# A change to a kernel

A Trainium2 kernel in raw Bass. Each change is traced through the code before it is run; then its result is given, and at the end why.

## The inputs

From the reference program:

~~~python
kernel_name = 'mk_gnn_preln_d1_gnn_r8_af5081'
_drawn_inputs = setup_inputs
def setup_inputs(seed: int=0):
    np.random.seed(seed)
    _w = jnp.asarray
    def _rec_inputs():
        import jax
        import jax.numpy as jnp
        _gk = jax.random.key(seed)
        x = -0.000202 + 1 * jax.random.normal(jax.random.fold_in(_gk, 1), (12500, 128), jnp.float32)
        src = jax.random.randint(jax.random.fold_in(_gk, 2), (200000,), 0, 12500, jnp.int32)
        dst = jax.random.randint(jax.random.fold_in(_gk, 3), (200000,), 0, 12500, jnp.int32)
        _o = jnp.argsort(dst, stable=True)
        src = src[_o]
        dst = dst[_o]
        return (x, src, dst)
    x, src, dst = _rec_inputs()
    def _L0_gnn_setup():
        import jax, jax.numpy as jnp
        import numpy as np
        N, E, F, H, L = (6250, 75000, 128, 128, 5)
        key = jax.random.key(seed)
        ks = jax.random.split(key, 16)
        s = 1.0 / np.sqrt(H)
        u = lambda k, shape: jax.random.uniform(k, shape, jnp.float32, -s, s)
        return {'x': jax.random.normal(ks[0], (N, F), jnp.float32), 'edge_index': jax.random.randint(ks[1], (2, E), 0, N, jnp.int64), 'enc_w1': u(ks[2], (H, F)), 'enc_b1': u(ks[3], (H,)), 'enc_w2': u(ks[4], (H, H)), 'enc_b2': u(ks[5], (H,)), 'conv_w': u(ks[6], (L, H, H)), 'gru_wih': u(ks[7], (3 * H, H)), 'gru_whh': u(ks[8], (3 * H, H)), 'gru_bih': u(ks[9], (3 * H,)), 'gru_bhh': u(ks[10], (3 * H,)), 'dec_w1': u(ks[11], (H, H)), 'dec_b1': u(ks[12], (H,)), 'dec_w2': u(ks[13], (F, H)), 'dec_b2': u(ks[14], (F,))}
    _L0_gnn_all = _L0_gnn_setup()
    _L0_gnn_in = {k: v for k, v in _L0_gnn_all.items() if k in ('enc_w1', 'enc_b1', 'enc_w2', 'enc_b2', 'conv_w', 'gru_wih', 'gru_whh', 'gru_bih', 'gru_bhh', 'dec_w1', 'dec_b1', 'dec_w2', 'dec_b2')}
    del _L0_gnn_all
    return {'x': x, 'src': src, 'dst': dst, 'L0_gnn_enc_w1': _L0_gnn_in['enc_w1'], 'L0_gnn_enc_b1': _L0_gnn_in['enc_b1'], 'L0_gnn_enc_w2': _L0_gnn_in['enc_w2'], 'L0_gnn_enc_b2': _L0_gnn_in['enc_b2'], 'L0_gnn_conv_w': _L0_gnn_in['conv_w'], 'L0_gnn_gru_wih': _L0_gnn_in['gru_wih'], 'L0_gnn_gru_whh': _L0_gnn_in['gru_whh'], 'L0_gnn_gru_bih': _L0_gnn_in['gru_bih'], 'L0_gnn_gru_bhh': _L0_gnn_in['gru_bhh'], 'L0_gnn_dec_w1': _L0_gnn_in['dec_w1'], 'L0_gnn_dec_b1': _L0_gnn_in['dec_b1'], 'L0_gnn_dec_w2': _L0_gnn_in['dec_w2'], 'L0_gnn_dec_b2': _L0_gnn_in['dec_b2']}
def setup_inputs(seed=0):
    import zlib
    import numpy as np
    out = dict(_drawn_inputs(seed))
    spreads = {}
    factors = {'L0_gnn_enc_w1': 3.444,
     'L0_gnn_enc_b1': 5.835,
     'L0_gnn_enc_w2': 3.867,
     'L0_gnn_enc_b2': 9.198,
     'L0_gnn_conv_w': 4.2,
     'L0_gnn_gru_wih': 2.715,
     'L0_gnn_gru_whh': 21.298,
     'L0_gnn_gru_bih': 200.0,
     'L0_gnn_gru_bhh': 200.0,
     'L0_gnn_dec_b1': 8.0,
     'L0_gnn_dec_b2': 4.985}
    for name, (base, spread) in spreads.items():
        noise = np.random.default_rng([zlib.crc32(name.encode()), seed]).standard_normal(out[name].shape)
        drawn = base * np.exp(spread * noise) if base else spread * noise
        out[name] = jnp.asarray(drawn.astype(out[name].dtype))
    for name, factor in factors.items():
        out[name] = (out[name] * factor).astype(out[name].dtype)
    return out
~~~

## The kernel

This version passes the check below. Parts that the changes do not touch are left out, as marked.

~~~python
from contextlib import ExitStack
import concourse.bass as bass
from concourse import mybir
P = 128
F32 = mybir.dt.float32
F32R = mybir.dt.float32r
BF16 = mybir.dt.bfloat16
FP16 = mybir.dt.float16
U8 = mybir.dt.uint8
U16 = mybir.dt.uint16
I16 = mybir.dt.int16
I32 = mybir.dt.int32
ALU = mybir.AluOpType
ACT = mybir.ActivationFunctionType
AX_X = mybir.AxisListType.X
N_NODES = 12500
N_EDGES = 200000
LAYERS = 5
H = 128
EPS = 1e-5
X_PARTS = 4
CHUNK = 512
J = CHUNK // P
CHUNKS = -(-N_NODES // CHUNK)
LAST = CHUNKS - 1
LAST_J = -(-(N_NODES - LAST * CHUNK) // P)
NODES_PAD = LAST * CHUNK + LAST_J * P
BLOCKS = NODES_PAD // P
TILES = -(-N_EDGES // P)
GT = 8
GROUPS = -(-TILES // GT)
GROUP_NODES = NODES_PAD // GROUPS
TILE_NODES = GROUP_NODES // GT
MARGIN = 64
ROWS = P
SHIFTS = 2 * MARGIN
PLACE = 2 * H
STEPS = CHUNK // GROUP_NODES
ITER_TILES = STEPS * GT
TAIL_GROUPS = GROUPS - LAST * STEPS
SLOTS = 4
TILE_COLS = CHUNKS * ITER_TILES
GROUP_COLS = CHUNKS * STEPS
SUM_COLS = CHUNK - MARGIN + SHIFTS + ROWS
DENSE_CHUNKS = 14
FIRST_DENSE = 12
PIECE = 7
PIECES = BLOCKS // PIECE
UNITS = ((0, 4), (4, 7))
STRIP_UNITS = PIECES * len(UNITS)
RING_UNITS = 2 * len(UNITS)
PORTIONS = PIECES // 2
PORTION = 2 * PIECE
AHEAD, FRONT, LIGHT = 6, 12, 7
FIRST_BUILT, FIRST_STRIP, FIRST_PORTION = 6, 9, 0
SUB = 4
SUBS = DENSE_CHUNKS * CHUNK // SUB
SET = 4
SET_NODES = SET * SUB
CHUNK_SETS = CHUNK // SET_NODES
SETS = DENSE_CHUNKS * CHUNK_SETS
EIGHTH = 64
EIGHTHS = CHUNK // EIGHTH
HALF = EIGHTH // 2
EIGHTH_SETS = EIGHTH // SET_NODES
ALL_EIGHTHS = DENSE_CHUNKS * EIGHTHS
ROW = PIECE * EIGHTH
# ... lines 68 to 74 stand in the diff
WIN_ROWS = N_EDGES // GRAIN + 8
FIRST_COLS = -(-TILE_COLS // P)
KEY_TILES = 3 * DENSE_CHUNKS
KEY_BANKS = -(-KEY_TILES // J)
def cuts(n, parts):
    return [(n * i + parts - 1) // parts for i in range(parts + 1)]
X_AT = cuts(LAST, X_PARTS)
assert GROUP_NODES * GROUPS == NODES_PAD and GROUPS % SLOTS == 0 and STEPS == 2 * SLOTS and TAIL_GROUPS == SLOTS
assert PLACE + ROWS + ROWS // 2 <= CHUNK and 2 * (SUM_COLS - CHUNK) <= CHUNK
assert MARGIN <= GROUP_NODES and TILE_NODES * GT == GROUP_NODES and FIRST_DENSE < DENSE_CHUNKS
assert PIECE * PIECES == BLOCKS and PIECES % 2 == 0 and KEYS <= SET_COLS and KEYS < 2048 and 2 * DENSE_CHUNKS % J == 0
assert LAST % (2 * X_PARTS) == 0 and ALL_EIGHTHS % 2 == 0 and SET == 4
W_FOLD, W_HH, W_ENC1, W_ENC2, W_DEC1, W_DEC2 = 0, 3, 7, 8, 10, 11
W_CONV = (9, 6, 12, 13, 14)
W_BLOCKS = 15
W_LATER = 7
B_ENC1, B_ENC2, B_IH, B_HH, B_DEC1 = 0, 1, 2, 5, 8
B_COLS = 9
R, Z, N = 0, 1, 2
DUMP_ROWS = P
G_STEPS = 11
N_LOADS = 4
N_EDGE_LOADS = 4
N_CONSTS = 13
N_FLAGS = 5
def tiles_of(c, s):
    return min(GT, TILES - (c * STEPS + s) * GT) if isinstance(c, int) else GT
def in_turn(a, b):
    n = len(a) + len(b)
    both = [(len(a) and (2 * i + 1) * n / len(a), True, x) for i, x in enumerate(a)]
    both += [(len(b) and (2 * i + 1) * n / len(b), False, x) for i, x in enumerate(b)]
    return [(first, x) for _, first, x in sorted(both)]
def in_stages(*stages, between=None):
    for number in range(CHUNKS + len(stages) - 1):
        for s in reversed(range(len(stages))):
            chunk = number - s
            if stages[s] and 0 <= chunk <= LAST:
                stages[s](chunk, LAST_J if chunk == LAST else J)
        if between:
            between(number)
def wait(engine, semaphore, value):
    if not isinstance(value, int) or value > 0:
        engine.wait_ge(semaphore, value)
class Stage:
    def __init__(self, layer):
        self.layer = layer
        self.first = layer == 0
        self.dense = FIRST_DENSE if self.first else DENSE_CHUNKS
        self.c0 = self.dense
        self.gathered_chunks = LAST - self.dense
        self.steps = GROUPS - self.dense * STEPS
        self.n_pieces = self.dense * PIECES
        self.end = self.steps - LIGHT
        first, end = (self.c0 - 1, STEPS - 1), (LAST, TAIL_GROUPS - 1)
        self.groups = [divmod(g, STEPS) for g in range(first[0] * STEPS + first[1], end[0] * STEPS + end[1] + 1)]
        self.halves = 2 * (end[0] + 1) - (2 * first[0] + first[1] // SLOTS)
        self.staged = end[0] + 1 - first[0]
        self.moves = LAST - self.c0
        self.old_loads = (CHUNKS, 0) if self.first else (self.dense + 1, self.gathered_chunks)
        earlier = [Stage(n) for n in range(layer)]
        self.v = layer * CHUNKS
        self.group = sum(len(e.groups) for e in earlier) - (first[0] * STEPS + first[1])
        self.half = sum(e.halves for e in earlier) - (2 * first[0] + first[1] // SLOTS)
        self.iteration = sum(e.staged for e in earlier) - first[0]
        self.moved = sum(e.moves for e in earlier)
        self.move0 = self.moved - self.c0
        self.carry0 = self.iteration + first[0] - layer - self.c0 + 1
        self.strips = sum(e.dense for e in earlier)
        self.old = [sum(e.old_loads[i] for e in earlier) for i in range(2)]
        self.tiles_before = [sum(tiles_of(c, s) for e in earlier for c, s in e.groups if s % SLOTS == slot) for slot in range(SLOTS)]
        self.spread_gru()
    def sets_to(self, step):
        if step < FIRST_BUILT:
            return -(-CHUNK_SETS * (step + 1) // FIRST_BUILT)
        return min(SETS, CHUNK_SETS - (CHUNK_SETS - SETS) * (step + 1 - FIRST_BUILT) // (self.end - FIRST_BUILT))
    def units_to(self, step):
        all_units = self.dense * STRIP_UNITS
        return max(0, min(all_units, -(-all_units * (step + 1 - FIRST_STRIP) // (self.end - FIRST_STRIP))))
    def widened_to(self, step):
        if step < FIRST_STRIP - 1:
            return 0
        return min(self.dense * STRIP_UNITS, self.units_to(step) + len(UNITS))
# ... lines 157 to 163 left out
        before = AHEAD if step < 0 else self.pieces_to(step - 1)
# ... lines 165 to 167 left out
    def spread_gru(self):
        ready = [(self.strip_end(i) + 2, i) for i in range(self.dense)]
        ready += [((d + 1) * STEPS + (2 if d < self.gathered_chunks - 1 else 1), self.dense + d) for d in range(self.gathered_chunks)]
# ... lines 171 to 174 left out
        for i in range(self.dense - 1):
            assert self.gru_at[i] + 1 <= self.strip_end(i + 1)
        assert self.gru_at[LAST - 1] + 3 == self.gru_at[LAST] == self.steps
# ... lines 178 to 180 left out
        if not isinstance(c, int):
            at = self.c0 + 1
            return c * (2 * 16 * GT) + (self.gathered(at, s) - at * 2 * 16 * GT)
        slot = s % SLOTS
        return 16 * (self.tiles_before[slot] + sum(tiles_of(*g) for g in self.groups if g <= (c, s) and g[1] % SLOTS == slot))
    def bank_of(self, i):
        return i % 2 if 0 < self.layer < LAYERS - 1 else 0
    def bank_free(self, i):
        if i == 0:
            return self.strips - (self.layer > 1)
        return self.strips + i - (0 < self.layer < LAYERS - 1)
    def agg_bank(self, s):
        return 0 if self.first else s % 2
    def number_of(self, chunk):
        return self.order.index(chunk)
    def late_portions(self):
        return list(range((self.dense - 2) * J // PORTION, (self.dense * J - 1) // PORTION + 1))
    def piece(self, i, p):
        if not self.first and isinstance(i, int) and i == 0:
            late = Stage(self.layer - 1).late_portions() + [PORTIONS - 1]
            order = [portion for portion in range(PORTIONS) if portion not in late] + late
            return 2 * order[p // 2] + p % 2
        return p
    def unit(self, i, p, u):
        return (i + self.strips) * STRIP_UNITS + (p * len(UNITS) + u)
    def pieces_loaded(self, i, p):
        return (i + self.strips) * (16 * PIECES // 2) + 16 * (p // 2 + 1)
    def old_loaded(self, d, kind):
        return d * 16 + 16 * (self.old[kind] + 1)
def gnn(nc, x, src, dst, dst_next, firsts, group_firsts, dst_rows, windows, weights, biases, dec_b2, out):
    table = [nc.dram_tensor(f"table{i}", (NODES_PAD, 2 * H), F32, kind="Internal").ap() for i in range(2)]
    folded = nc.dram_tensor("folded", (LAYERS, P, 3 * H), F32, kind="Internal").ap()
    states = nc.dram_tensor("states", (CHUNKS, P, CHUNK), F32, kind="Internal").ap()
    adjacency = nc.dram_tensor("adjacency", (DENSE_CHUNKS, P, PIECES, EIGHTHS * ROW), U8, kind="Internal").ap()
    keys = nc.dram_tensor("keys", (P, 3 * SUBS), F32, kind="Internal").ap()
    sums = nc.dram_tensor("sums", (NODES_PAD + DUMP_ROWS, H), F32, kind="Internal").ap()
    def chunk_rows(rows, c, j):
        if j == J:
            return rows[0:LAST * CHUNK, :].rearrange("(c j p) f -> c p j f", p=P, j=J)[c, :, :, :]
        return rows[LAST * CHUNK:NODES_PAD, :].rearrange("(j p) f -> p j f", p=P)
    def by_tile(tile, j, f=H):
        return tile[:, 0:j * f].rearrange("p (j f) -> p j f", f=f)
    ctx = ExitStack()
    with ctx:
        def sb(name, shape, dt=F32):
            return ctx.enter_context(nc.sbuf_tensor(name, shape, dt))
        def ps(name):
            return ctx.enter_context(nc.psum_tensor(name, [P, CHUNK], F32))
        def sem(name):
            return ctx.enter_context(nc.semaphore(name))
        w = sb("w", [P, W_BLOCKS * H])
        b = sb("b", [P, B_COLS])
        b_rz = sb("b_rz", [P, 2])
        b2_all = sb("b2_all", [P, H])
        ones_all = sb("ones_all", [P, P])
        ones_bf = sb("ones_bf", [P, 1], BF16)
        identity = sb("identity", [P, P])
        src_all = sb("src_all", [P, TILE_COLS], I16)
        dst_rel = sb("dst_rel", [P, TILE_COLS], BF16)
        numbers = sb("numbers", [P, ROWS], BF16)
        starts = sb("starts", [P, GROUP_COLS], I32)
        flags = sb("flags", [P, N_FLAGS])
        n_outside = sb("n_outside", [1, 1], I32)
        src_stage = sb("src_stage", [P, ITER_TILES], I32)
        dst_stage = sb("dst_stage", [P, ITER_TILES])
        rows = sb("rows", [P, H])
        running = sb("running", [P, SUM_COLS])
        chunk_sum = sb("chunk_sum", [P, CHUNK])
        strip_sum = sb("strip_sum", [P, CHUNK])
        h_old = [sb("h_old0", [P, CHUNK]), sb("h_old1", [P, CHUNK])]
        gate_r = sb("gate_r", [P, CHUNK])
        gate_z = sb("gate_z", [P, CHUNK])
        gate_n = sb("gate_n", [P, CHUNK])
        diff = sb("diff", [P, CHUNK])
        h_new = sb("h_new", [P, CHUNK])
        pre_n = gate_r
        table_stage = sb("table_stage", [P, J * 2 * H])
        by_half = table_stage[:, :].bitcast(F32R).rearrange("p (j i f) -> p j i f", i=2, f=H)
        first_states = [h_new, chunk_sum]
        relu_h, decT = gate_n, diff
        out_stage = table_stage[:, 0:CHUNK]
        x_stage = table_stage[:, CHUNK:2 * CHUNK]
        x_norm, xT, encT = gate_r, gate_z, gate_n
        early_room = ExitStack()
        room = early_room.enter_context(nc.sbuf_tensor("room", [P, ROOM + HOT_ROOM], F32))
        early_room.close()
        parts = sb("parts", [P, BLOCKS, 2, H], F32R)
        counts = sb("counts", [P, 2, PIECE, CHUNK], F32R)
        raw = sb("raw", [P, 2, EIGHTHS, ROW], U8)
        messages = sb("messages", [P, SLOTS, GT, 2, H], F32R)
        selection = sb("selection", [P, 2, GT, ROWS], F32R)
        taken = [0]
        def carve(elements, dt=F32, size=4):
            at = taken[0]
            taken[0] += (elements * size + 3) // 4
            assert taken[0] <= ROOM
            piece = room[:, at:taken[0]]
            return piece if dt is F32 else piece.bitcast(dt)
        first_room = carve(NODES_PAD + DUMP_ROWS)
        x_rows = first_room[:, 0:NODES_PAD]
        zeros = first_room
        dst_f = carve(TILE_COLS)
        stats = carve(BLOCKS * 6).rearrange("p (k s) -> p k s", s=6)
        mean, rstd, ln_a, ln_b = (carve(BLOCKS) for _ in range(4))
        first_i = carve(FIRST_COLS, I32)
        first_f = carve(FIRST_COLS)
        limit_i = carve(DENSE_CHUNKS, I32)
        limit = carve(DENSE_CHUNKS)
        tile_f = carve(DENSE_CHUNKS)
        tile_i = carve(DENSE_CHUNKS, I32)
        start_f = carve(DENSE_CHUNKS)
        start_i = carve(DENSE_CHUNKS, I32)
        grain_i = carve(DENSE_CHUNKS, I32)
        b2_row = carve(H)[0:1, :]
        lower = carve(P)
        dump_i = carve(1, I32)
        dump = carve(1)
        tile_src = carve(1, I32)
        tile_dst = carve(1)
        tile_row = carve(1)
        tile_dup = carve(1)
        tile_index = carve(1, I32)
        tile_diag, tile_equal, tile_before, tile_messages, tile_sums = (carve(P) for _ in range(5))
        tile_halves = carve(2 * H)
        sum_rows = carve(CHUNK)
        cols_i = carve(ROWS, I32)
        group_firsts_i = carve(GROUP_COLS, I32)
        group_first = carve(GROUP_COLS)
        bases_i = carve(GROUP_COLS, I32)
        assert taken[0] <= BUILD_ROOM
        taken[0] = BUILD_ROOM
        edge_keys = carve(3 * SUBS)
        first_stages = [table_stage[:, :], carve(J * 2 * H)]
        assert taken[0] <= BLOCKS * 2 * H
        taken[0] = BLOCKS * 2 * H
        second = taken[0] + PIECE * CHUNK
        eighth_words = BLOCKS * EIGHTH // 4
        eighth_counts = room[:, second:second + 2 * eighth_words].bitcast(U16).rearrange("p (u k d) -> p u k d", u=2, d=HALF)
        eighth_rows = room[:, second:second + 2 * eighth_words].bitcast(U8).rearrange("p (u n e) -> p u n e", u=2, n=PIECES)
        keys_at = second + 2 * eighth_words
        chunk_keys = [room[:, keys_at:keys_at + 3 * KEY_SETS], h_old[1][:, 0:3 * KEY_SETS]]
# ... lines 322 to 329 stand in the diff
        assert hot_words + low_words + KEYS // 2 <= (W_BLOCKS - W_LATER) * H and 3 * KEY_SETS <= CHUNK
        t_low = carve(SUBS)
        start = t_low[:, 0:GROUP_COLS]
        dst_next_all_room = carve(max(TILE_COLS, SUBS), I32)
        dst_next_all = dst_next_all_room[:, 0:TILE_COLS]
        t_key = dst_next_all_room[:, 0:SUBS].bitcast(F32)
        limits_i = carve(SUBS, I32)
        t_in = limits_i.bitcast(F32)
        dst_i_room = carve(max(TILE_COLS, SUBS), I32)
        dst_i = dst_i_room[:, 0:TILE_COLS]
        src_i = carve(TILE_COLS, I32)
        limits = carve(SUBS)
        falls = limits[:, 0:TILE_COLS]
        before_limit = [carve(SUBS, BF16, 2) for _ in range(2)]
        tile_dsts = carve(SUBS, I32)
        edges = carve(2 * SUBS, I32)
        fold_stage = edges[:, 0:LAYERS * 3 * H].bitcast(F32).rearrange("p (l e) -> p l e", l=LAYERS)
        t_u = dst_i_room[:, 0:SUBS].bitcast(F32)
        t_high, t_weight = limits, t_in
        def by_sub(values):
            return values.rearrange("p (k e) -> p k e", e=P)
        first_halves = [stage.bitcast(F32R).rearrange("p (j i f) -> p j i f", i=2, f=H) for stage in first_stages]
        edges_of = edges.rearrange("p (k i e) -> p k i e", i=2, e=P)
        agg0_ps, strip_bank = ps("agg_ps"), ps("strip_ps")
        strip_ps = strip_bank[:, :]
        r_ps, z_ps = ps("r_ps"), ps("z_ps")
        four_ps = ctx.enter_context(nc.psum_tensor("four_ps", [P, 4 * CHUNK], F32))
        spare_ps, hn_ps, table_ps, dec_ps = (four_ps[:, i * CHUNK:(i + 1) * CHUNK] for i in range(4))
        agg_ps = [agg0_ps[:, :], spare_ps]
        placed_ps = [agg[:, PLACE:PLACE + ROWS] for agg in agg_ps]
        cols_ps = [agg[:, CHUNK - ROWS // 2:CHUNK] for agg in agg_ps]
        set_ps = [four_ps[:, i * SET_BANKS * CHUNK:(i + 1) * SET_BANKS * CHUNK].rearrange("p (t c) -> p t c", t=SET)[:, :, 0:KEYS] for i in range(2)]
        tr_ps, enc1_ps, enc2_ps = r_ps, z_ps, hn_ps
        key_ps = [dec_ps, strip_ps]
        fold_ps = [agg_ps[1], strip_ps]
        strip_banks = [strip_ps, dec_ps]
        edges_loaded = sem("edges_loaded")
        fold_sum = sem("fold_sum")
        fold_out = sem("fold_out")
        fold_stored = sem("fold_stored")
        fold_loaded = sem("fold_loaded")
        loaded = sem("loaded")
        x_loaded = [sem(f"x_loaded{i}") for i in range(X_PARTS)]
        consts = sem("consts")
        prep = sem("prep")
        hot_limits = sem("hot_limits")
        limit_sum = sem("limit_sum")
        tiles_found = sem("tiles_found")
        tile_dsts_loaded = sem("tile_dsts_loaded")
        windows_found = sem("windows_found")
        windows_loaded = sem("windows_loaded")
        b2_sum = sem("b2_sum")
        keys_made = sem("keys_made")
        keys_turned = sem("keys_turned")
        keys_out = sem("keys_out")
        keys_stored = sem("keys_stored")
        key_cols_there = sem("key_cols_there")
        keys_loaded = [sem("keys_loaded0"), sem("keys_loaded1")]
        weights_again = sem("weights_again")
        flags_sum = sem("flags_sum")
        n_ready = sem("n_ready")
        ln_var = sem("ln_var")
        ln_std = sem("ln_std")
        normed = sem("normed")
        transposed = sem("transposed")
        xT_ready = sem("xT_ready")
        enc1_done = sem("enc1_done")
        encT_ready = sem("encT_ready")
        enc2_done = sem("enc2_done")
        h0_ready = sem("h0_ready")
        first_tables_stored = [sem("first_tables_stored0"), sem("first_tables_stored1")]
        first_states_stored = [sem("first_states_stored0"), sem("first_states_stored1")]
        src_staged = sem("src_staged")
        turns = [sem(f"{name}_turns") for name in ("pool", "act", "pe", "sp")]
        gathered = [sem(f"gathered{i}") for i in range(SLOTS)]
        dst_staged = sem("dst_staged")
        cols_there = sem("cols_there")
        selected = sem("selected")
        summed = sem("summed")
        combined = sem("combined")
        placed = sem("placed")
        agg_added = sem("agg_added")
        chunk_moved = sem("chunk_moved")
        carried = sem("carried")
# ... lines 414 to 464 left out
        def _(sp):
# ... lines 466 to 528 left out
            def load_keys(c):
                wait(sp, hot, (c - 1) * CHUNK_SETS)
                sp.dma_start(chunk_keys[c % 2].rearrange("p (i s) -> p i s", i=3),
                             keys.rearrange("p (i c s) -> c p i s", i=3, s=KEY_SETS)[c, :, :, :]).then_inc(keys_loaded[c % 2], 16)
            def load_piece(k, i, p):
                wait(sp, expanded, (i + k.strips) * STRIP_UNITS + (p - 2) * len(UNITS) + len(UNITS))
# ... lines 535 to 545 left out
            def next_portion(k, portion):
                if k.layer < LAYERS - 1:
                    sp.wait_ge(unit_used, (k.strips + k.dense - 1) * STRIP_UNITS + (portion + 1) * 2 * len(UNITS))
                    stored = max(k.number_of(c) for c in range(portion * PORTION // J, last_chunk_of(portion) + 1))
                    load_portion(k.layer + 1, portion, stored)
            def next_portions(k, step):
                late = k.late_portions()
                for portion in range(PORTIONS - 1):
                    used = (k.dense - 1) * PIECES + 2 * portion + 2
                    if portion not in late and k.pieces_to(step - 2) < used <= k.pieces_to(step - 1):
                        next_portion(k, portion)
                if step == k.gru_at[k.dense - 1] + 5:
                    for portion in late:
                        next_portion(k, portion)
            def first_layer(k):
                following = Stage(1)
                def load_after(i, p):
                    i, p = divmod(i * PIECES + p + 2, PIECES)
                    if i < k.dense:
                        load_piece(k, i, p)
                    else:
                        load_piece(following, i - k.dense, p)
# ... lines 568 to 585 left out
                def after_unit(n):
                    n += len(UNITS)
                    if n < k.dense * STRIP_UNITS and n % len(UNITS) == len(UNITS) - 1:
# ... lines 589 to 683 left out
        def _(pool):
# ... lines 685 to 692 left out
            const(nc.gpsimd.iota(h_old[0][:, 0:KEYS].bitcast(I32), pattern=[[1, KEYS]], base=1, channel_multiplier=0))
# ... lines 694 to 704 left out
            assert n_consts[0] == N_CONSTS
# ... lines 706 to 758 left out
        def _(act):
# ... lines 760 to 800 left out
                last.then_inc(keys_out, 1)
            def gates(v, j):
                n = j * P
                act.wait_ge(gates_ps, 4 * v + 1)
                wait(act, gru, 5 * v)
                nc.scalar.activation(gate_r[:, 0:n], r_ps[:, 0:n], ACT.Sigmoid, bias=b_rz[:, R:R + 1]).then_inc(gates_rz, 1)
                act.wait_ge(gates_ps, 4 * v + 2)
                nc.scalar.activation(gate_z[:, 0:n], z_ps[:, 0:n], ACT.Sigmoid, bias=b_rz[:, Z:Z + 1]).then_inc(gates_rz, 1)
            def candidate(v, j):
                n = j * P
                act.wait_ge(gru, 5 * v + 2)
                nc.scalar.activation(gate_n[:, 0:n], pre_n[:, 0:n], ACT.Tanh, bias=b[:, B_IH + N:B_IH + N + 1]).then_inc(cand, 1)
            def make_table(v, j, rows=table_ps):
                act.wait_ge(table_sum, v + (CHUNKS + 1))
                act.wait_ge(table_stored, 16 * (v + CHUNKS))
                nc.scalar.activation(by_half[:, 0:j, 0, :], by_tile(rows, j), ACT.Copy).then_inc(table_hi, 1)
            def relu_state(v, n, j):
                act.wait_ge(gru, 5 * v + 5)
                wait(act, dec1_done, n)
                nc.scalar.activation(relu_h[:, 0:j * P], h_new[:, 0:j * P], ACT.Relu).then_inc(relu_ready, 1)
            def relu_first(n, j):
                act.wait_ge(dec1_done, n + 1)
                wait(act, dec2_done, n)
                nc.scalar.activation(decT[:, 0:j * P], table_ps[:, 0:j * P], ACT.Relu, bias=b[:, B_DEC1:B_DEC1 + 1]).then_inc(decT_ready, 1)
            def sigmoid_out(n, j):
                act.wait_ge(dec_biased, n + 1)
                nc.scalar.activation(out_stage[:, 0:j * P], out_stage[:, 0:j * P], ACT.Sigmoid).then_inc(dec_sig, 1)
            def count_edges(m):
                eighth, j = divmod(m, EIGHTH_SETS)
                if j == 0:
                    wait(act, counts_stored[eighth % 2], 16 * (eighth // 2))
                act.wait_ge(built, m + 1)
                nc.scalar.activation(eighth_counts[:, eighth % 2, :, j * SET_NODES // 2:(j + 1) * SET_NODES // 2].rearrange("p k (t d) -> p k t d", t=SET),
                                     set_ps[m % 2].rearrange("p t (k d) -> p k t d", d=SUB // 2), ACT.Copy).then_inc(counts_out, 1)
            def expand_unit(k, i, p, u):
                a, e = UNITS[u]
                unit = k.unit(i, p, u)
                act.wait_ge(raw_loaded[p % 2], k.pieces_loaded(i, p))
                if k.first:
                    wait(act, unit_used, unit - (len(UNITS) - 1))
                else:
                    wait(act, unit_used, unit - (RING_UNITS - 1))
                if k.layer == 1 and i == 0 and u == 0:
                    if p == 0:
                        act.wait_ge(unit_used, k.strips * STRIP_UNITS)
                    if p == 1:
                        act.wait_ge(hot, SETS)
                        for side in range(2):
                            act.wait_ge(counts_stored[side], 16 * ALL_EIGHTHS // 2)
                to = counts[:, 0 if k.first else p % 2, a:e, :].rearrange("p k (q d) -> p k q d", d=EIGHTH)
                nc.scalar.activation(to, raw[:, p % 2, :, a * EIGHTH:e * EIGHTH].rearrange("p q (k d) -> p k q d", d=EIGHTH),
                                     ACT.Copy).then_inc(expanded, 1)
            def expand(k, i, p):
                for u in range(len(UNITS)):
                    expand_unit(k, i, p, u)
            def strip_done(k, i):
                act.wait_ge(unit_used, (i + k.strips + 1) * STRIP_UNITS)
                nc.scalar.activation(strip_sum[:, :], strip_banks[k.bank_of(i)], ACT.Copy).then_inc(strip_out, 1)
            def chunk_step(layer, t, v, n, j):
                last_layer = layer == LAYERS - 1
                if t == 1:
                    gates(v, j)
                if t == 2:
                    candidate(v, j)
                if t == 3 and last_layer:
                    relu_state(v, n, j)
                if t == 4:
                    (relu_first(n, j) if last_layer else make_table(v, j))
                if t == 6 and last_layer:
                    sigmoid_out(n, j)
            def first_layer(k):
                following = Stage(1)
                def gru_steps(step, *now):
                    for chunk, t in k.active(step):
                        n, j = k.order.index(chunk), LAST_J if chunk == LAST else J
                        if t in now and t == 2:
                            gates(n, j)
                        if t in now and t == 3:
                            candidate(n, j)
                        if t in now and t == 4:
                            make_table(n, j, r_ps)
                def unit_after(n):
                    i, m = divmod(n, STRIP_UNITS)
                    if m == 0 and i > 0:
                        strip_done(k, i - 1)
                    n += len(UNITS)
                    if n < k.dense * STRIP_UNITS:
                        i, m = divmod(n, STRIP_UNITS)
                        expand_unit(k, i, *divmod(m, len(UNITS)))
                for step in range(k.steps):
                    gru_steps(step, 2, 3)
                    work = in_turn(range(k.units_to(step - 1), k.units_to(step)), range(k.sets_to(step - 1), k.sets_to(step)))
                    for at, (is_unit, n) in enumerate(work):
                        if at == min(3, len(work) - 1):
                            gru_steps(step, 4)
                        if is_unit:
                            unit_after(n)
                        else:
                            count_edges(n)
                    if not work:
                        gru_steps(step, 4)
                    if step == FIRST_STRIP - 1:
                        expand_unit(k, 0, 0, 0)
                        expand_unit(k, 0, 0, 1)
                    if step >= k.end:
                        for i, p in k.pieces_at(step):
                            expand(following, i - k.dense, p)
                            if p == 0:
                                strip_done(k, k.dense - 1)
                for step in range(k.steps, k.steps + G_LAST):
                    gru_steps(step, 2, 3, 4)
            def layers(k):
                layer = k.layer
                following = None if layer == LAYERS - 1 else Stage(layer + 1)
                def widen(i, p):
                    if i < DENSE_CHUNKS:
                        expand(k, i, p)
                    else:
                        expand(following, 0, p)
                    if p == 0 and i > 0:
                        strip_done(k, i - 1)
                def gru_steps(step):
                    active = k.active(step)
                    for chunk, t in active:
                        if t != 3:
                            chunk_step(layer, t, k.v + k.order.index(chunk), k.order.index(chunk), LAST_J if chunk == LAST else J)
                    for chunk, t in active:
                        if t == 3:
                            chunk_step(layer, t, k.v + k.order.index(chunk), k.order.index(chunk), LAST_J if chunk == LAST else J)
                for i, p in k.pieces_at(-1):
                    widen(i, p)
                for step in range(k.steps):
                    for i, p in k.pieces_at(step):
                        widen(i, p)
                    if not following and step == k.steps - LIGHT:
                        strip_done(k, DENSE_CHUNKS - 1)
                    gru_steps(step)
                for step in range(k.steps, k.steps + G_LAST):
                    gru_steps(step)
            def general():
                def one_chunk(layer, c, j):
                    v = c + layer * CHUNKS
                    gates(v, j)
                    candidate(v, j)
                    if layer < LAYERS - 1:
                        make_table(v, j)
                    else:
                        relu_state(v, c, j)
                        relu_first(c, j)
                        sigmoid_out(c, j)
                for layer in range(LAYERS):
                    one_chunk(layer, 0, J)
                    with act.Fori(1, LAST) as c:
                        one_chunk(layer, c, J)
                    one_chunk(layer, LAST, LAST_J)
            choose(act, general, first_layer, layers)
        @block.vector
        def _(dve):
            n_prep = [0]
            def done(instruction):
                n_prep[0] += 1
                instruction.then_inc(prep, 1)
                dve.wait_ge(prep, n_prep[0])
            def on_each(row, n):
                return row.rearrange("p (t f) -> p t f", t=1).broadcast_to([P, n, row.shape[1]])
            def along(values, n):
                return values.rearrange("p (t f) -> p t f", f=1).broadcast_to([P, values.shape[1], n])
            ops = nc.vector
            dve.wait_ge(edges_loaded, 16 * N_EDGE_LOADS)
            dve.wait_ge(consts, N_CONSTS)
            done(ops.tensor_copy(first_f, first_i))
            done(ops.tensor_copy(limits, limits_i))
            for i in range(FIRST_COLS):
                wait(dve, limit_sum, i - 1)
                ops.tensor_scalar(before_limit[i % 2], limits, first_f[:, i:i + 1], None, ALU.is_gt).then_inc(hot_limits, 1)
            done(ops.tensor_copy(limit, limit_i))
            done(ops.tensor_copy(numbers[:, :], cols_i))
            done(ops.tensor_copy(dump, dump_i))
            dve.wait_ge(limit_sum, FIRST_COLS)
            done(ops.tensor_scalar(tile_f, agg_ps[0][:, 0:DENSE_CHUNKS], -1.0, 0.0, ALU.add, ALU.max))
            ops.tensor_copy(tile_i, tile_f).then_inc(tiles_found, 1)
            def stats_of(c, j):
                for t in range(j):
                    last = ops.bn_stats(stats[:, bass.ds(c * J + t, 1), :].rearrange("p a s -> p (a s)"),
                                        x_rows[:, bass.ds(c * CHUNK + t * H, H)])
                return last
            for i in range(X_PARTS):
                dve.wait_ge(x_loaded[i], 16)
                with dve.Fori(X_AT[i] // 2, X_AT[i + 1] // 2) as pair:
                    stats_of(pair * 2, J)
                    stats_of(pair * 2 + 1, J)
            done(stats_of(LAST, LAST_J))
# ... lines 993 to 1188 left out
            def one_hots(m):
                wait(dve, built, m - HOTS + 1)
                c, at = m // CHUNK_SETS, m % CHUNK_SETS * SET
# ... lines 1192 to 1194 left out
                for t in range(SET):
                    key = of[:, at + t:at + t + 1]
                    weight = of[:, KEY_SETS + at + t:KEY_SETS + at + t + 1]
                    ops.tensor_scalar(key_hot[m % HOTS][:, t, :], key_cols, key, weight, ALU.is_equal, ALU.mult)
                pairs = of[:, 2 * KEY_SETS + at:2 * KEY_SETS + at + SET].bitcast(BF16).rearrange("p (t o f) -> p t o f", o=1, f=2)
                columns = key_cols[:, 0:P].rearrange("p (t o f) -> p t o f", t=1, f=2)
                ops.tensor_tensor(low_hot[m % HOTS].rearrange("p t (o f) -> p t o f", f=2), columns.broadcast_to([P, SET, P // 2, 2]),
                                  pairs.broadcast_to([P, SET, P // 2, 2]), ALU.is_equal).then_inc(hot, 1)
            def first_layer(k):
# ... lines 1204 to 1216 left out
                ops.tensor_copy(key_cols, h_old[0][:, 0:KEYS].bitcast(I32)).then_inc(key_cols_there, 1)
# ... lines 1218 to 1343 left out
        def _(pe):
# ... lines 1345 to 1463 left out
            def build_counts(m):
                pe.wait_ge(hot, m + 1)
                wait(pe, counts_out, m - 1)
                for t in range(SET):
                    last = mm(set_ps[m % 2][:, t, :], low_hot[m % HOTS][:, t, :], key_hot[m % HOTS][:, t, :], start=True, stop=True, skip_group_check=True)
# ... lines 1469 to 1485 left out
            def first_layer(k):
                c0 = k.c0
                following = Stage(1)
                def gru_steps(step, *now):
                    for chunk, t in k.active(step):
# ... lines 1491 to 1493 left out
                        elif chunk < k.dense:
# ... lines 1495 to 1505 left out
                for step in range(k.steps):
# ... lines 1507 to 1511 left out
                    for at, (is_unit, n) in enumerate(work):
                        if at == place_at:
                            place_group(k, c, s)
                        if is_unit:
                            i, m = divmod(n, STRIP_UNITS)
# ... lines 1517 to 1521 left out
                    if step >= k.end:
                        for i, p in k.pieces_at(step):
                            sum_piece(following, i - k.dense, p)
# ... lines 1525 to 1616 left out
HOT_ROOM = SET * KEYS // 2 + SET * P // 2
ROOM = (BLOCKS * 2 * H + 2 * PIECE * CHUNK + 2 * PIECE * CHUNK // 4 + SLOTS * GT * 2 * H + 2 * GT * ROWS)
# ... lines 1619 to 1660 left out
~~~

## The check

Each version is built for the chip and then run in the instruction-level simulator with its race detector on. The run must end, and the outputs must be finite and agree with the reference within bounds. A version can fail by a data race, a semaphore race, a deadlock, NaN or inf, wrong values, a read of memory that it has not written, or a refusal by the build. The simulator fills memory that was never written with NaN and refuses most reads of bytes that still belong to an earlier tile.

## Change 1, to the kernel above

~~~diff
--- before.py
+++ after.py
@@ -68,7 +68,7 @@
 SET_BANKS = SET // 2
 SET_COLS = CHUNK // 2
 G_LAST = 7
-HOTS = 2
+HOTS = 3
 KEYS = BLOCKS * SUB // 2
 KEY_SETS = CHUNK // SUB
 GRAIN = 16
@@ -322,8 +322,10 @@
         assert keys_at + 3 * KEY_SETS <= second + PIECE * CHUNK
         hot_words, low_words = SET * KEYS // 2, SET * P // 2
         w_later = w[:, W_LATER * H:W_BLOCKS * H]
-        key_rooms = [room[:, ROOM:ROOM + hot_words], w_later[:, 0:hot_words]]
-        low_rooms = [room[:, ROOM + hot_words:ROOM + HOT_ROOM], w_later[:, hot_words:hot_words + low_words]]
+        third_hots = sb("third_hots", [P, hot_words + low_words])
+        key_rooms = [room[:, ROOM:ROOM + hot_words], w_later[:, 0:hot_words], third_hots[:, 0:hot_words]]
+        low_rooms = [room[:, ROOM + hot_words:ROOM + HOT_ROOM], w_later[:, hot_words:hot_words + low_words],
+                     third_hots[:, hot_words:hot_words + low_words]]
         key_hot = [r.bitcast(BF16).rearrange("p (t k) -> p t k", t=SET) for r in key_rooms]
         low_hot = [r.bitcast(BF16).rearrange("p (t k) -> p t k", t=SET) for r in low_rooms]
         key_cols = w_later[:, hot_words + low_words:hot_words + low_words + KEYS // 2].bitcast(FP16)
~~~

### Trace

1. The diff, hunk by hunk.
   - Hunk 1: `HOTS` goes from 2 to 3. It sets the ring index `m % HOTS` for `key_hot` and `low_hot`, and the wait `built, m - HOTS + 1`.
   - Hunk 2: a new SBUF tensor `third_hots`, `[P, hot_words + low_words]` F32, becomes the third entry of `key_rooms` and `low_rooms`. No semaphore or PSUM bank is added.

2. Sizes.
   - CHUNKS = 25, LAST = 24, LAST_J = 2, NODES_PAD = 12544 and BLOCKS = 98.
   - KEYS = 98*4//2 = 196, `hot_words` = 4*196/2 = 392 and `low_words` = 4*128/2 = 256.
   - `third_hots` is therefore 648 words, or 2592 bytes per partition.
   - The bitcast to BF16 gives 784 = 4*196 and 512 = 4*128 elements, so both rearranges are legal.
   - The assert on `w_later` needs 648 + 98 = 746 <= 1024, which holds.

3. Does the added tensor fit?
   - Printed tensors ahead of `room` come to about 43,110 bytes before padding. The largest are `w` 7680, `src_all` and `dst_rel` 6400, `running` 2816, `h_old` 4096, the gates 6144 and `table_stage` 4096.
   - `room` is ROOM + HOT_ROOM words. ROOM = 25088 + 7168 + 1792 + 8192 + 2048 = 44288 words = 177,152 bytes, and HOT_ROOM = 648 words = 2592 bytes.
   - The passing peak is thus about 222,854 bytes against 229,376 active. That is above the 208 KiB left once the default DMA scratch is reserved, so this build must reserve less.
   - Whether `third_hots` raises the peak depends on where it lands.

4. Where does it land?
   - `room` is entered in `early_room` and released by `early_room.close()`. `parts`, `counts`, `raw`, `messages` and `selection` are then allocated over the released bytes.
   - In bytes they are 100352 + 28672 + 7168 + 32768 + 8192 = 177,152, exactly ROOM words. Every size is a multiple of 32, so no padding enters.
   - `selection` ends at word ROOM of `room`. The next `sb(...)` is `third_hots`, since only carves and views stand between.
   - It takes words ROOM to ROOM + 648 of the released range. The peak does not rise, so the space question closes in favour of the build.

5. Who else uses those words?
   - `key_rooms[0]` is `room[:, ROOM:ROOM + hot_words]`, and `low_rooms[0]` is `room[:, ROOM + hot_words:ROOM + HOT_ROOM]`.
   - `third_hots[:, 0:392]` is the same 392 words, and its remaining 256 words match `low_rooms[0]`.
   - Slots 0 and 2 of the ring are therefore one memory. Only slot 1, in `w_later`, is separate.

6. Does a wait still protect the shared bytes? The first trips of `one_hots(m)`, with `wait(dve, built, m - HOTS + 1)`:
   - m=0: value -2, no wait; writes slot 0.
   - m=1: value -1, no wait; writes `w_later`.
   - m=2: value 0, and `wait` skips it because the value is not above 0; writes slot 2, the bytes of slot 0.
   - m=3: waits for built >= 1; writes slot 0, the bytes set 2 was just put in.
   - PE reads slot 0 in `build_counts(0)` after hot >= 1, and slot 2 in `build_counts(2)` after hot >= 3.
   - Writing set 2 needs `build_counts(0)` finished, that is built >= 1. Writing set 3 needs built >= 3, but the code asks for 1.

7. Could something else order them?
   - `sets_to(0)` = ceil(32/6) = 6, so sets 0 to 5 belong to step 0.
   - `one_hots` lines 1192 to 1194 and the DVE step loop are left out. The printed `load_keys` feeds `keys_loaded`, which concerns DMA rather than PE's progress on a set.
   - Middle trip, m=200: slot 2, wait built >= 198. Set 198 was in slot 0 and its build raises built to 199, so the wait is one short. For m=201 in slot 0, set 200 needs built >= 201 but the wait asks 199.
   - Last trip, m=447: slot 0, wait 445, while set 446 in slot 2 needs 447. The shortfall recurs in every cycle of three.

8. The other side of the ring.
   - `counts_out, m - 1` guards `set_ps[m % 2]`, which is unchanged.
   - `hot, (c - 1) * CHUNK_SETS` tells that DVE has read the keys, independently of HOTS.
   - Slot 1 with wait m - 2 covers m - 3, the previous user of that slot, so it stays sound.
   - DVE needs only `hot` from itself and PE still finds `hot` raised, so no hang appears.

9. Weighing. The build should accept the kernel. The first fault met is DVE writing set 2's one-hots over bytes that PE's matmuls of set 0 may still read, with no semaphore between them. Set 3 over set 2 follows at once. Wrong counts could result too, but the unordered accesses come first. The forecast is a data race.

Verdict before the run: it fails with a data race (chance of passing: 4 in 100).

### Result

The version read memory that it had not written, or went out of bounds.

~~~text
RuntimeError: Attempt to read data for sbuf tensor room (id: 33) accessed memory that's potentially conflicting with
  - third_hots (line 226, 
~~~

## Trying a fix

Step 5 of the trace found it. The cut message names `room` and `third_hots`: slot 0's words ROOM to ROOM + 648 are also `third_hots`. A repair must allocate the third slot before `room`, while `w_later` has 278 unused words for its low half, which limits the added space.

~~~diff
--- before.py
+++ after.py
@@ -262,4 +262,5 @@
         x_stage = table_stage[:, CHUNK:2 * CHUNK]
         x_norm, xT, encT = gate_r, gate_z, gate_n
+        third_hots = sb("third_hots", [P, SET * KEYS // 2])
         early_room = ExitStack()
         room = early_room.enter_context(nc.sbuf_tensor("room", [P, ROOM + HOT_ROOM], F32))
@@ -323,12 +324,12 @@
         hot_words, low_words = SET * KEYS // 2, SET * P // 2
         w_later = w[:, W_LATER * H:W_BLOCKS * H]
-        third_hots = sb("third_hots", [P, hot_words + low_words])
+        third_low = hot_words + low_words + KEYS // 2
         key_rooms = [room[:, ROOM:ROOM + hot_words], w_later[:, 0:hot_words], third_hots[:, 0:hot_words]]
         low_rooms = [room[:, ROOM + hot_words:ROOM + HOT_ROOM], w_later[:, hot_words:hot_words + low_words],
-                     third_hots[:, hot_words:hot_words + low_words]]
+                     w_later[:, third_low:third_low + low_words]]
         key_hot = [r.bitcast(BF16).rearrange("p (t k) -> p t k", t=SET) for r in key_rooms]
         low_hot = [r.bitcast(BF16).rearrange("p (t k) -> p t k", t=SET) for r in low_rooms]
         key_cols = w_later[:, hot_words + low_words:hot_words + low_words + KEYS // 2].bitcast(FP16)
-        assert hot_words + low_words + KEYS // 2 <= (W_BLOCKS - W_LATER) * H and 3 * KEY_SETS <= CHUNK
+        assert third_low + low_words <= (W_BLOCKS - W_LATER) * H and 3 * KEY_SETS <= CHUNK
         t_low = carve(SUBS)
         start = t_low[:, 0:GROUP_COLS]
~~~

All three slots are now disjoint, so `built >= m - 2` covers set m - 3, the previous user. The low half ends at word 1002 of 1024. The peak grows by 1568 bytes to about 224,422, below 229,376, but the scratch reserve is not printed. The other risk is that the unprinted reload behind `weights_again` omits, or comes too early for, the tail of `w_later`. Chance of passing: 80 in 100.

The patched version passed the check.

The run confirms that the patched version passes; it was not run on a chip. The patch cures the fault: the three slots share no bytes, and the wait is the change's own. No overlap or part of the change is given up, but the peak grows and `w_later` keeps 22 spare words. The hunks were not tested apart. "must allocate the third slot before `room`" is too strong: enlarging `HOT_ROOM` and slicing the slot from `room` would also separate it.

## Why change 1 failed

The deciding rule is the check's own: most reads are refused when the bytes still belong to another tensor. Before the change, both slots had their own bytes and `wait(dve, built, m - HOTS + 1)` covered set m - 2, the slot's previous user. A wait counted by the number of slots covers a slot's own previous user, so it falls short where another slot with a later set uses the same bytes.

A chip would be open to harm (not run). The engines run independently and synchronize only through semaphores, as the Trainium skill's architecture page states, and no sufficient wait stands in the printed lines, so PE could multiply set 2's one-hots as set 0's.

The trace in hindsight. Steps 4 to 6 hold and reach the real cause. The wrong step is 9: "the unordered accesses come first". It assumed that the race detector would speak before the check on whose data the bytes hold, and did not test this against the stated rule that the simulator "refuses most reads of bytes that still belong to an earlier tile".

Step 5 had already put two tensor names on the same words. A read under one name after a write under the other meets that rule directly, which pointed to the memory-read outcome.

Step 8 also slips in saying that DVE needs only `hot` from itself: `one_hots` waits on `built`, which follows PE's matmuls. In the patched version DVE still waits on PE through `built`, and the run ended, so the finding of no hang is unaffected.

To carry over. When a tensor is allocated after another was released early, compute where it lands and compare it with every view still taken of the old tensor. If two names share bytes, test reads against the ownership check before forecasting a race.
